# A change to a kernel

A Trainium2 kernel in raw Bass. Each change is traced through the code before it is run; then its result is given, and at the end why.

## The inputs

From the reference program:

~~~python
kernel_name = 'mk_conv_preact_d4_conv_nchw8_r4_adc212'
~~~

The reference program's inputs, by name, type and shape:

~~~text
x: float32 [2, 8, 256, 256]
L0_conv_w1: float32 [8, 256, 1024]
L0_conv_b1: float32 [8, 1024]
L0_conv_w2: float32 [8, 1024, 256]
L0_conv_b2: float32 [8, 256]
L1_conv_weight: float32 [8, 8, 3, 3]
L1_conv_bias: float32 [8]
L2_conv_w1: float32 [8, 256, 1024]
L2_conv_b1: float32 [8, 1024]
L2_conv_w2: float32 [8, 1024, 256]
L2_conv_b2: float32 [8, 256]
L3_conv_w1: float32 [8, 256, 1024]
L3_conv_b1: float32 [8, 1024]
L3_conv_w2: float32 [8, 1024, 256]
L3_conv_b2: float32 [8, 256]
~~~

## The kernel

This version passes the check below.

~~~python
from contextlib import ExitStack
import concourse.bass as bass
import concourse.mybir as mybir
F32 = mybir.dt.float32
F32R = mybir.dt.float32r
ALU = mybir.AluOpType
ACT = mybir.ActivationFunctionType
AX = mybir.AxisListType
B, C, N, D, H = 2, 8, 256, 256, 1024
PART = 128
DC = D // PART
NC = N // PART
TOK = B * N
HT = H // PART
NPAIR = C // 2
LAYERS = 3
BCOLS = C * HT + C * DC
GN_EPS = 1e-5
RING = 4
KS = 3
ROWS = PART // C
OUTR = ROWS - (KS - 1)
NBLK = -(-D // OUTR)
LASTROW = D + 2 - ROWS
NP = N + 2
DP = D + 2
TILES = -(-NBLK // 2)
CRING = 3
STORED = [-(-PART // OUTR), NBLK - 1, NBLK]
def pieces_back():
    pieces = []
    for k in range(NBLK):
        d, end = OUTR * k, min(OUTR * (k + 1), D)
        j = d - LASTROW + 1 if k == NBLK - 1 else 1
        while d < end:
            c = d // PART
            n = min(end, (c + 1) * PART) - d
            if pieces and n == OUTR and pieces[-1][3] == OUTR and pieces[-1][4] == c:
                k0, blocks, j0, nj, c, p0 = pieces.pop()
                pieces.append((k0, blocks + 1, j0, nj, c, p0))
            else:
                pieces.append((k, 1, j, n, c, d % PART))
            d, j = d + n, j + n
    return pieces
HALVED = (C - 1, C)
def units(E):
    return 2 * HT if isinstance(E, int) and E in HALVED else HT
def slots(E, layer=None):
    return HT * (E + sum(E > h for h in HALVED)) if isinstance(E, int) else HT * E + (2 * HT if layer else 0)
def evicts(E, layer=None):
    return DC * (E + sum(E > h for h in HALVED)) if isinstance(E, int) else DC * E + (2 * DC if layer else 0)
ONE_BATCH = {7: 0, 8: 1, 9: 0, 10: 1}
def batches(J):
    return (ONE_BATCH[J],) if isinstance(J, int) and J in ONE_BATCH else tuple(range(B))
def jobs_weighed(J, late):
    return B * J - sum(J > j for j in ONE_BATCH) if isinstance(J, int) else B * J - (len(ONE_BATCH) if late else 0)
USUAL = dict(sums=0, aggregate=1, mean=3, deviate=3, variance=5, eps=6, scale=7)
def jobs_of(P, ee, f):
    if not isinstance(P, int):
        if f == 0:
            return [(2 * P + ee, USUAL, 2 * P - 2 if ee else 2 * P + 2, P - 1 if ee else NPAIR)]
        return [] if ee else [(P + 7, USUAL, 2 * (P - NPAIR * f) + 2, NPAIR)]
    E = 2 * P + ee
    if E == 0:
        return [(1, dict(sums=4, aggregate=5, mean=6, deviate=6, variance=7), 2, NPAIR)]
    if E == 1:
        return [(1, dict(eps=0, scale=1), 2, NPAIR)]
    if E == 7:
        return [(6, USUAL, 4, 2),
                (7, dict(sums=10, aggregate=11, mean=12, deviate=12, variance=13, eps=13, scale=14), 6, 3)]
    if E == 8:
        return [(10, dict(sums=4, aggregate=4, mean=6, deviate=6, variance=7, eps=7, scale=7), 0, NPAIR),
                (11, dict(sums=9, aggregate=10, mean=11, deviate=11, variance=12, eps=13, scale=15), 2, NPAIR)]
    if P >= 5 and ee == 0 and P + 1 < LAYERS * NPAIR:
        return [(P + 7, USUAL, (2 * P + 2) % C, NPAIR)]
    return []
def job_for(P, f):
    if isinstance(P, int):
        return {0: 0, 1: 1, 2: 2, 3: 4, 4: 10}.get(P, P + 6)
    return P if f == 0 else P + 6
def known(value):
    return value if isinstance(value, int) else -1
def norms_of(P, ee, f):
    E = 2 * P + ee
    if isinstance(P, int) and E in HALVED:
        return {} if E == C - 1 else {7: (E, 1, 10), 10: (E + 1, 0, 9), 12: (E + 1, 1, 10)}
    if isinstance(P, int) and E == LAYERS * C - 1:
        return {}
    if ee and f == 0 and not isinstance(P, int):
        J = 2 * P
    else:
        J = job_for(P + 1 if ee else P, f)
    return {2: (E + 1, 0, J), 4: (E + 1, 1, J)}
def split_at(P, ee, t):
    E = 2 * P + ee
    if isinstance(P, int):
        if E == LAYERS * C - 1:
            return None
        if E == C:
            return t - 4 if 4 <= t < 12 else None
    return t if t < HT else None
def build(nc, x, w1, b1, w2, b2, cw, cb, out):
    x1_dram = nc.dram_tensor("x1_scratch", (C, DP, TOK), F32, kind="Internal").ap()
    x2_dram = nc.dram_tensor("x2_scratch", (B, NBLK, ROWS, C, N), F32, kind="Internal").ap()
    with ExitStack() as ctx:
        def sb(name, shape, dt=F32, where=ctx):
            return where.enter_context(nc.sbuf_tensor(name, shape, dt))
        def bank(name):
            return ctx.enter_context(nc.psum_tensor(name, [PART, 512], F32))
        def sem(name):
            return ctx.enter_context(nc.semaphore(name))
        XT = sb("XT", [PART, DC, B, C, N])
        with ExitStack() as use:
            W1raw = sb("W1raw", [PART, DC, H], F32, use)
            W2raw = sb("W2raw", [PART, HT, D], F32, use)
        with ExitStack() as use:
            Ch = sb("Ch", [PART, CRING, 2, NP], F32R, use)
            Cl = sb("Cl", [PART, CRING, 2, NP], F32R, use)
        sb("W_region", [PART, DC * H + HT * D])
        W1h = sb("W1h", [PART, 2, DC, H], F32R)
        W1l = sb("W1l", [PART, 2, DC, H], F32R)
        W2h = sb("W2h", [PART, 2, HT, D], F32R)
        W2l = sb("W2l", [PART, 2, HT, D], F32R)
        XN = sb("XN", [PART, B, DC, N])
        Xh = sb("Xh", [PART, 2, DC, B, N], F32R)
        Xl = sb("Xl", [PART, 2, DC, B, N], F32R)
        ident = sb("ident", [PART, PART])
        ones_mean = sb("ones_mean", [PART, PART])
        half = sb("half", [PART, B])
        bias_rows = sb("bias_rows", [BCOLS, LAYERS, PART])
        BT = sb("BT", [PART, LAYERS * BCOLS])
        BN = sb("BN", [PART, B, 2, 6])
        MV = sb("MV", [PART, B, 2])
        MEAN = sb("MEAN", [PART, B])
        DM = sb("DM", [PART, B])
        Q = sb("Q", [PART, B])
        VE = sb("VE", [PART, B])
        RS = sb("RS", [PART, B])
        ST = sb("ST", [PART, NPAIR + 1, 2 * B])
        CST = sb("CST", [PART, 2 * B])
        conv_rep = sb("conv_rep", [PART, C, KS * KS])
        conv_out = sb("conv_out", [PART, C * KS * KS])
        conv_bias = sb("conv_bias", [PART, 1])
        conv_mean = sb("conv_mean", [PART, 1])
        conv_abs = sb("conv_abs", [PART, C * KS * KS])
        conv_sum = sb("conv_sum", [PART, 1])
        conv_neg = sb("conv_neg", [PART, C, KS * KS])
        conv_sign = sb("conv_sign", [PART, C, KS * KS])
        diag = sb("diag", [PART, KS, C, ROWS])
        mask = sb("mask", [PART, KS, ROWS])
        band_tap = sb("band_tap", [PART, KS, C, ROWS])
        band_sum = sb("band_sum", [PART, C, ROWS])
        BAND = sb("BAND", [PART, KS, C, ROWS], F32R)
        CN = sb("CN", [PART, 2, 2, NP])
        with ExitStack() as use:
            NAT = sb("NAT", [PART, NPAIR, B, 2, NC, D], F32, use)
        with ExitStack() as use:
            XFIN = sb("XFIN", [PART, 2, DC, B, N], F32, use)
            OUTT = sb("OUTT", [PART, B, NC, D], F32, use)
        XC = sb("XC", [PART, B, NBLK, NP])
        HR = sb("HR", [PART, 2, TOK])
        Hh = sb("Hh", [PART, RING, TOK], F32R)
        Hl = sb("Hl", [PART, RING, TOK], F32R)
        G1 = [bank(f"G1_{i}") for i in range(2)]
        ACC = [[bank(f"ACC_{i}_{m}") for m in range(DC)] for i in range(2)]
        STAT = bank("STAT")
        TR = bank("TR")
        ROT = [ACC[1][0], ACC[1][1], ACC[0][0], ACC[0][1]]
        x_in = [sem(f"x_in{g}") for g in range(NPAIR)]
        w1_in, w2_in, bias_in, conv_in = sem("w1_in"), sem("w2_in"), sem("bias_in"), sem("conv_in")
        consts, diag_zero = sem("consts"), sem("diag_zero")
        in_tr, in_evac_act, in_evac_dve = sem("in_tr"), sem("in_evac_act"), sem("in_evac_dve")
        bias_tr, bias_t = sem("bias_tr"), sem("bias_t")
        bn_done, mv_done, mean_mm, dm_done = sem("bn_done"), sem("mv_done"), sem("mean_mm"), sem("dm_done")
        q_done, var_mm, ve_done, rs_done, st_done = (sem("q_done"), sem("var_mm"), sem("ve_done"), sem("rs_done"),
                                                     sem("st_done"))
        whi, wlo = sem("whi"), sem("wlo")
        xn_done, xhi, xlo = sem("xn_done"), sem("xhi"), sem("xlo")
        g1_done, gelu_done, hhi, hlo, g2_done = (sem("g1_done"), sem("gelu_done"), sem("hhi"), sem("hlo"),
                                                 sem("g2_done"))
        evicted = sem("evicted")
        prep = sem("prep")
        x1_out, xc_in = sem("x1_out"), sem("xc_in")
        x1_last = [sem(f"x1_last{b}") for b in range(B)]
        xc_last = [sem(f"xc_last{b}") for b in range(B)]
        cst_done, pads = sem("cst_done"), sem("pads")
        cn_done, chi, clo, conv_mm, cscaled, cadded = (sem("cn_done"), sem("chi"), sem("clo"), sem("conv_mm"),
                                                       sem("cscaled"), sem("cadded"))
        x2_out = [[sem(f"x2_out{b}_{n}") for n in range(len(STORED))] for b in range(B)]
        x2_in = [sem(f"x2_in{b}") for b in range(B)]
        out_tr, out_evac = sem("out_tr"), sem("out_evac")
        out_st = [sem(f"out_st{b}") for b in range(B)]
        block = ctx.enter_context(nc.Block())
        def wait(eng, s, value):
            if not isinstance(value, int) or value > 0:
                eng.wait_ge(s, value)
        def acc(E, ee, b):
            return ACC[(ee + b) % 2]
        def batch_of(E, t):
            return t // HT if units(E) > HT else None
        def width(b):
            return TOK if b is None else N
        @block.sync
        def _(sp):
            def load_x(g):
                for b in range(B):
                    sp.dma_start(NAT[:, g, b], x[b, 2 * g:2 * g + 2].rearrange("e (c p) d -> p e c d", p=PART)
                                 ).then_inc(x_in[g], 16)
            def load_w1(f, e, E):
                wait(sp, wlo, 8 * E - 4)
                sp.dma_start(W1raw[:], w1[f][e].rearrange("(c p) h -> p c h", p=PART)).then_inc(w1_in, 16)
            def load_w2(f, e, E):
                wait(sp, wlo, 8 * E)
                sp.dma_start(W2raw[:], w2[f][e].rearrange("(t p) d -> p t d", p=PART)).then_inc(w2_in, 16)
            load_x(0)
            load_w1(0, 0, 0)
            for f in range(LAYERS):
                sp.dma_start(bias_rows[0:C * HT, f, :], b1[f].rearrange("e (t p) -> (e t) p", p=PART)
                             ).then_inc(bias_in, 16)
                sp.dma_start(bias_rows[C * HT:BCOLS, f, :], b2[f].rearrange("e (c p) -> (e c) p", p=PART)
                             ).then_inc(bias_in, 16)
            load_w2(0, 0, 0)
            load_x(1)
            load_w1(0, 1, 1)
            for i in range(C):
                sp.dma_start(conv_rep[i * ROWS:(i + 1) * ROWS], cw[:, i].rearrange("o a b -> o (a b)").unsqueeze(0)
                             .broadcast_to([ROWS, C, KS * KS])).then_inc(conv_in, 16)
            sp.dma_start(conv_out[:], cw.rearrange("o i a b -> o (i a b)").unsqueeze(1)
                         .broadcast_to([C, ROWS, C * KS * KS])).then_inc(conv_in, 16)
            sp.dma_start(conv_bias[:], cb.unsqueeze(1).unsqueeze(2).broadcast_to([C, ROWS, 1])
                         ).then_inc(conv_in, 16)
            load_x(2)
            load_w2(0, 1, 1)
            load_x(3)
            def store_x1(e, bs, done):
                sp.wait_ge(evicted, evicts(e + 1) - (DC if bs == (0,) else 0))
                cols = slice(bs[0] * N, (bs[-1] + 1) * N)
                rows = x1_dram[e, :, cols].rearrange("r (b n) -> r b n", n=N)
                for i, b in enumerate(bs):
                    sp.dma_start(rows[1:D + 1, i].rearrange("(c p) n -> p c n", p=PART), XT[:, :, b, e]
                                 ).then_inc(done, 16)
                sp.dma_start(rows[0:1], XT[0:1, 0, bs[0]:bs[-1] + 1, e]).then_inc(done, 16)
                sp.dma_start(rows[D + 1:DP], XT[PART - 1:PART, DC - 1, bs[0]:bs[-1] + 1, e]).then_inc(done, 16)
            def load_xc(e, bs, stored, value, done):
                if e == 0:
                    sp.wait_ge(in_tr, B * C)
                sp.wait_ge(stored, value)
                lo, mid, hi = e * ROWS, e * ROWS + OUTR, (e + 1) * ROWS
                last = NBLK - 1
                for b in bs:
                    rows = x1_dram[e, :, b * N:(b + 1) * N]
                    sp.dma_start(XC[lo:mid, b, 0:last, 1:N + 1],
                                 rows[0:OUTR * last].rearrange("(k j) n -> j k n", j=OUTR)).then_inc(done, 16)
                    sp.dma_start(XC[mid:hi, b, 0:last - 1, 1:N + 1],
                                 rows[OUTR:OUTR * last].rearrange("(k j) n -> j k n", j=OUTR)[0:KS - 1]
                                 ).then_inc(done, 16)
                    sp.dma_start(XC[mid:hi, b, last - 1, 1:N + 1], rows[OUTR * last:OUTR * last + KS - 1]
                                 ).then_inc(done, 16)
                    sp.dma_start(XC[lo:hi, b, last, 1:N + 1], rows[LASTROW:DP]).then_inc(done, 16)
            for E in range(2, C + 1):
                f, e = divmod(E, C)
                if E >= 3:
                    store_x1(E - 3, (0, 1), x1_out)
                load_w1(f, e, E)
                if E >= 3:
                    load_xc(E - 3, (0, 1), x1_out, 64 * (E - 2), xc_in)
                load_w2(f, e, E)
            store_x1(C - 2, (0, 1), x1_out)
            load_xc(C - 2, (0, 1), x1_out, 64 * (C - 1), xc_in)
            for b in range(B):
                store_x1(C - 1, (b,), x1_last[b])
                load_xc(C - 1, (b,), x1_last[b], 48, xc_last[b])
            def read_x2(b, n):
                sp.wait_ge(x2_out[b][n], 16 * (STORED[n] - (STORED[n - 1] if n else 0)))
                for k, blocks, j, nj, c, p0 in pieces_back():
                    if k < STORED[n] and (n == 0 or k >= STORED[n - 1]):
                        sp.dma_start(XT[p0:p0 + blocks * nj, c, b],
                                     x2_dram[b, k:k + blocks, j:j + nj].rearrange("k j o n -> k j (o n)")
                                     ).then_inc(x2_in[b], 16)
            for b in range(B):
                for i in range(TILES):
                    sp.wait_ge(cadded, b * TILES + i + 1)
                    for k in range(2 * i, min(2 * i + 2, NBLK)):
                        n = sum(k >= end for end in STORED)
                        sp.dma_start(x2_dram[b, k].rearrange("j o n -> o j n"), XC[:, b, k, 1:N + 1]
                                     ).then_inc(x2_out[b][n], 16)
                    if i == STORED[0] // 2 + 2:
                        read_x2(b, 0)
                for n in range(1, len(STORED)):
                    read_x2(b, n)
            load_w1(1, 1, C + 1)
            load_w2(1, 1, C + 1)
            with sp.Fori(2, C) as e:
                load_w1(1, e, C + e)
                load_w2(1, e, C + e)
            def store_out(e, b, n):
                wait(sp, out_evac, 2 * n - 1 + b)
                sp.dma_start(out[b, e].rearrange("(c p) d -> p c d", p=PART), OUTT[:, b]).then_inc(out_st[b], 16)
            with sp.Fori(0, 3) as e:
                load_w1(2, e, 2 * C + e)
                load_w2(2, e, 2 * C + e)
            with sp.Fori(3, C) as e:
                load_w1(2, e, 2 * C + e)
                store_out(e - 3, 0, e - 2)
                load_w2(2, e, 2 * C + e)
                store_out(e - 3, 1, e - 2)
            for e in range(C - 3, C):
                for b in range(B):
                    store_out(e, b, e + 1)
            for b in range(B):
                sp.wait_ge(out_st[b], 16 * C)
        @block.gpsimd
        def _(pool):
            nc.gpsimd.memset(ident[:], 0.0).then_inc(diag_zero, 1)
            nc.gpsimd.memset(ones_mean[:], 1.0 / PART).then_inc(consts, 1)
            nc.gpsimd.memset(half[:], -0.5).then_inc(consts, 1)
            nc.gpsimd.memset(diag[:], 0.0).then_inc(diag_zero, 1)
            pool.wait_ge(diag_zero, 1)
            nc.gpsimd.affine_select(out=ident[:], in_=ident[:], compare_op=ALU.not_equal, fill=1.0, base=0,
                                    pattern=[[-1, PART]], channel_multiplier=1).then_inc(consts, 1)
            pool.wait_ge(diag_zero, 2)
            for kw in range(KS):
                nc.gpsimd.affine_select(out=diag[:, kw], in_=diag[:, kw], compare_op=ALU.not_equal, fill=1.0,
                                        base=1 - kw, pattern=[[-ROWS, C], [-1, ROWS]], channel_multiplier=1
                                        ).then_inc(consts, 1)
            def rstd(J, bs=slice(0, B)):
                wait(pool, ve_done, J + 1)
                nc.gpsimd.tensor_tensor(RS[:, bs], VE[:, bs], half[:, bs], ALU.pow).then_inc(rs_done, 1)
            def normalise_tile(q):
                b, i = divmod(q, TILES)
                own = slice(2 * i, min(2 * i + 2, NBLK))
                wait(pool, clo, q - 1)
                nc.gpsimd.tensor_scalar(CN[:, q % 2, 0:own.stop - own.start], XC[:, b, own], CST[:, b:b + 1],
                                        CST[:, B + b:B + b + 1], ALU.mult, ALU.add).then_inc(cn_done, 1)
            with pool.Fori(0, 7) as J:
                rstd(J)
            rstd(7, slice(0, 1))
            for q in range(B * TILES):
                if q % TILES == 0:
                    pool.wait_ge(cst_done, NPAIR + q // TILES)
                    pool.wait_ge(pads, 2 + 2 * (q // TILES))
                normalise_tile(q)
                if q == 7:
                    rstd(8, slice(1, 2))
                if q == 19:
                    rstd(9, slice(0, 1))
            rstd(10, slice(1, 2))
            with pool.Fori(11, 3 + 4 * NPAIR - 1) as J:
                rstd(J)
        @block.scalar
        def _(act):
            def x_evac(i):
                e, b = divmod(i, B)
                act.wait_ge(in_tr, i + 1)
                src = ROT[i] if i < 4 else TR
                nc.scalar.activation(XT[:, :, b, e], src[:].rearrange("p (c n) -> p c n", c=DC), ACT.Copy
                                     ).then_inc(in_evac_act, 1)
            def w_hi(E, par, k, layer):
                if k < 4:
                    wait(act, w1_in, 16 * (E + 1))
                    wait(act, g1_done, slots(E - 1, layer))
                    c, hh = divmod(k, 2)
                    at = slice(hh * 512, hh * 512 + 512)
                    dst, src = W1h[:, par, c, at], W1raw[:, c, at]
                else:
                    wait(act, w2_in, 16 * (E + 1))
                    wait(act, g2_done, slots(E - 1, layer))
                    at = slice(2 * (k - 4), 2 * (k - 4) + 2)
                    dst, src = W2h[:, par, at], W2raw[:, at]
                nc.scalar.activation(dst, src, ACT.Copy).then_inc(whi, 1)
            def norm(E, par, e, b, J, layer):
                wait(act, st_done, J + 1)
                wait(act, xlo, 2 * E + b - 1)
                at = XT[:, :, b, e] if isinstance(e, int) else XT[:, :, b, bass.ds(e, 1)]
                nc.scalar.activation(XN[:, b], at, ACT.Identity, bias=ST[:, NPAIR, B + b:B + b + 1],
                                     scale=ST[:, NPAIR, b:b + 1]).then_inc(xn_done, 1)
                wait(act, xn_done, 2 * E + b + 1)
                wait(act, g1_done, slots(E - 1, layer))
                nc.scalar.activation(Xh[:, par, :, b], XN[:, b], ACT.Copy).then_inc(xhi, 1)
            def gelu(E, t, func, col, layer):
                s, n = slots(E, layer) + t, width(batch_of(E, t))
                wait(act, g1_done, s + 1)
                wait(act, hlo, s - 1)
                nc.scalar.activation(HR[:, t % 2, 0:n], G1[t % 2][:, 0:n], func, bias=BT[:, bass.ds(col, 1)]
                                     ).then_inc(gelu_done, 1)
                wait(act, gelu_done, s + 1)
                wait(act, g2_done, s - RING + 1)
                nc.scalar.activation(Hh[:, t % RING, 0:n], HR[:, t % 2, 0:n], ACT.Copy).then_inc(hhi, 1)
            def out_evac_step(E, b):
                n = E - 2 * C
                wait(act, out_tr, 2 * n + b + 1)
                wait(act, out_st[b], 16 * n)
                nc.scalar.activation(OUTT[:, b].rearrange("p c d -> p (c d)"), TR[:], ACT.Copy
                                     ).then_inc(out_evac, 1)
            def pair(P, f, func):
                for ee in range(2):
                    E, e = 2 * P + ee, 2 * (P - NPAIR * f) + ee
                    norms = norms_of(P, ee, f)
                    for t in range(units(E)):
                        gelu(E, t, func, BCOLS * f + HT * e + t % HT, f)
                        k = split_at(P, ee, t)
                        if k is not None:
                            w_hi(E + 1, 1 - ee, k, f)
                        if t in norms:
                            En, b, J = norms[t]
                            en = En % C if isinstance(En, int) else e + 1
                            norm(En, En % 2 if isinstance(En, int) else 1 - ee, en, b, J, f)
                        if known(E) == 0 and t in (0, 2):
                            x_evac(4 + t)
                        if known(E) == 1 and t % 2 == 0:
                            x_evac(8 + t)
                        if f == 2 and t in (5, 7):
                            if not isinstance(P, int) or E > 2 * C:
                                out_evac_step(E - 1, (t - 5) // 2)
            for i in (0, 2):
                x_evac(i)
            for k in range(4):
                w_hi(0, 0, k, 0)
            for b in range(B):
                norm(0, 0, 0, b, 0, 0)
            for k in range(4, 8):
                w_hi(0, 0, k, 0)
            act.wait_ge(bias_t, 1)
            pair(0, 0, ACT.Gelu_apprx_tanh)
            with act.Fori(1, 3) as P:
                pair(P, 0, ACT.Gelu_apprx_tanh)
            pair(3, 0, ACT.Gelu_apprx_tanh)
            act.wait_ge(prep, 4 + KS)
            act.wait_ge(wlo, 8 * (C + 1))
            for q in range(B * TILES + 2):
                if q < B * TILES:
                    w = 1 if q % TILES == TILES - 1 else 2
                    wait(act, cn_done, q + 1)
                    wait(act, conv_mm, q - CRING + 1)
                    nc.scalar.activation(Ch[:, q % CRING, 0:w], CN[:, q % 2, 0:w], ACT.Copy).then_inc(chi, 1)
                if q >= 2:
                    w = N if (q - 2) % TILES == TILES - 1 else 2 * N
                    wait(act, conv_mm, q - 1)
                    bank_q = ROT[(q - 2) % 4][:, 0:w]
                    nc.scalar.activation(bank_q, bank_q, ACT.Identity, bias=conv_bias[:, 0:1],
                                         scale=conv_mean[:, 0:1]).then_inc(cscaled, 1)
                if q == 20:
                    norm(C, 0, 0, 0, 9, 1)
            pair(4, 1, ACT.Gelu_apprx_tanh)
            with act.Fori(5, 7) as P:
                pair(P, 1, ACT.Gelu_apprx_tanh)
            pair(7, 1, ACT.Gelu_apprx_tanh)
            pair(8, 2, ACT.Gelu)
            with act.Fori(9, 11) as P:
                pair(P, 2, ACT.Gelu)
            pair(11, 2, ACT.Gelu)
            for b in range(B):
                out_evac_step(3 * C - 1, b)
        @block.vector
        def _(dve):
            def x_evac(i):
                e, b = divmod(i, B)
                dve.wait_ge(in_tr, i + 1)
                src = ROT[i] if i < 4 else TR
                nc.vector.tensor_copy(XT[:, :, b, e], src[:].rearrange("p (c n) -> p c n", c=DC)
                                      ).then_inc(in_evac_dve, 1)
            def sums(J, e):
                for b in batches(J):
                    for i in range(2):
                        at = XT[:, :, b, e + i] if isinstance(e, int) else XT[:, :, b, bass.ds(e + i, 1)]
                        nc.vector.bn_stats(BN[:, b, i], at).then_inc(bn_done, 1)
            def sums_done(J, late=False):
                wait(dve, bn_done, 2 * (jobs_weighed(J, late) + len(batches(J))))
            def aggregate(J):
                for b in batches(J):
                    nc.vector.bn_aggr(MV[:, b], BN[:, b].rearrange("p i s -> p (i s)")).then_inc(mv_done, 1)
            def deviate(J):
                bs = batches(J)
                own = slice(bs[0], bs[-1] + 1)
                wait(dve, mean_mm, J + 1)
                nc.vector.tensor_copy(MEAN[:, own], STAT[:, own])
                nc.vector.tensor_tensor(DM[:, own], MV[:, own, 0], STAT[:, own], ALU.subtract).then_inc(dm_done, 1)
                wait(dve, dm_done, J + 1)
                for b in bs:
                    nc.vector.scalar_tensor_tensor(Q[:, b:b + 1], DM[:, b:b + 1], DM[:, b:b + 1], MV[:, b, 1:2],
                                                   ALU.mult, ALU.add).then_inc(q_done, 1)
            def add_eps(J):
                bs = batches(J)
                wait(dve, var_mm, J + 1)
                nc.vector.tensor_scalar(VE[:, bs[0]:bs[-1] + 1], STAT[:, B + bs[0]:B + bs[-1] + 1], GN_EPS, None,
                                        ALU.add).then_inc(ve_done, 1)
            def scale_shift(J, slot):
                bs = batches(J)
                own = slice(bs[0], bs[-1] + 1)
                wait(dve, rs_done, J + 1)
                at = slice(slot, slot + 1) if isinstance(slot, int) else bass.ds(slot, 1)
                nc.vector.tensor_copy(ST[:, at, own], RS[:, own].unsqueeze(1))
                nc.vector.scalar_tensor_tensor(ST[:, at, B + bs[0]:B + bs[-1] + 1], MEAN[:, own].unsqueeze(1), -1.0,
                                               RS[:, own].unsqueeze(1), ALU.mult, ALU.mult).then_inc(st_done, 1)
            def w_lo(E, par, k):
                wait(dve, whi, 8 * E + k + 1)
                if k < 4:
                    c, hh = divmod(k, 2)
                    at = slice(hh * 512, hh * 512 + 512)
                    dst, src, high = W1l[:, par, c, at], W1raw[:, c, at], W1h[:, par, c, at]
                else:
                    at = slice(2 * (k - 4), 2 * (k - 4) + 2)
                    dst, src, high = W2l[:, par, at], W2raw[:, at], W2h[:, par, at]
                nc.vector.tensor_tensor(dst, src, high.bitcast(F32), ALU.subtract).then_inc(wlo, 1)
            def x_lo(E, par, b):
                wait(dve, xhi, 2 * E + b + 1)
                nc.vector.tensor_tensor(Xl[:, par, :, b], XN[:, b], Xh[:, par, :, b].bitcast(F32), ALU.subtract
                                        ).then_inc(xlo, 1)
            def h_lo(E, t, layer):
                n = width(batch_of(E, t))
                wait(dve, hhi, slots(E, layer) + t + 1)
                nc.vector.tensor_tensor(Hl[:, t % RING, 0:n], HR[:, t % 2, 0:n],
                                        Hh[:, t % RING, 0:n].bitcast(F32), ALU.subtract).then_inc(hlo, 1)
            def evict(E, par, e, f, b=None):
                wait(dve, g2_done, slots(E, f) + (HT if b is None else (b + 1) * HT))
                if f == 2:
                    wait(dve, out_tr, 2 * (E - 2 * C) - 2)
                n = width(b)
                for m in range(DC):
                    bs = slice(0, B) if b is None else slice(b, b + 1)
                    at = XT[:, m, bs, e] if isinstance(e, int) else XT[:, m, bs, bass.ds(e, 1)]
                    dst = XFIN[:, par, m] if f == 2 else at
                    nc.vector.scalar_tensor_tensor(
                        dst, acc(E, par, b or 0)[m][:, 0:n].rearrange("p (b n) -> p b n", n=N),
                        BT[:, bass.ds(BCOLS * f + C * HT + DC * e + m, 1)],
                        at, ALU.add, ALU.add).then_inc(evicted, 1)
            def to_partitions(g, b):
                own = slice(g * PART // NPAIR, (g + 1) * PART // NPAIR)
                cols = slice(0, 2 * B) if b is None else slice(b, 2 * B, B)
                nc.vector.tensor_copy(CST[own, cols], ST[own, g, cols]).then_inc(cst_done, 1)
            def double_edges(b):
                dve.wait_ge(xc_in, 16 * 8 * (C - 1))
                dve.wait_ge(xc_last[b], 16 * 4)
                nc.vector.tensor_copy(XC[:, b, :, 0:1], XC[:, b, :, 1:2]).then_inc(pads, 1)
                nc.vector.tensor_copy(XC[:, b, :, NP - 1:NP], XC[:, b, :, N:N + 1]).then_inc(pads, 1)
            def pair(P, f):
                for ee in range(2):
                    E, e = 2 * P + ee, 2 * (P - NPAIR * f) + ee
                    jobs, norms = jobs_of(P, ee, f), norms_of(P, ee, f)
                    for t in range(units(E)):
                        for J, steps, src, slot in jobs:
                            if steps.get("aggregate") == t and steps["sums"] != t:
                                sums_done(J, f > 0)
                        if t == 2 and not (known(E) in (0, C)):
                            if known(E) == 2 * C:
                                evict(E - 1, 1 - ee, C - 1, 1)
                            elif known(E) == C + 1:
                                evict(C, 0, 0, 1, 1)
                            else:
                                evict(E - 1, 1 - ee, e - 1, f)
                        if t == HT + 2:
                            evict(E, ee, e, f, 0)
                        h_lo(E, t, f)
                        k = split_at(P, ee, t)
                        if k is not None:
                            w_lo(E + 1, 1 - ee, k)
                        for J, steps, src, slot in jobs:
                            if steps.get("sums") == t:
                                if known(E) == 0:
                                    dve.wait_ge(in_evac_act, 4)
                                    dve.wait_ge(in_evac_dve, 4)
                                if known(E) == C:
                                    dve.wait_ge(x2_in[1], 16 * len(pieces_back()))
                                if known(J) == 7:
                                    dve.wait_ge(evicted, evicts(C) - DC)
                                elif f == 0 and ee:
                                    wait(dve, evicted, evicts(2 * P, 0))
                                elif known(P) == 7 or f == 2:
                                    wait(dve, evicted, evicts(2 * P - 4, 1))
                                sums(J, src)
                            if steps.get("aggregate") == t:
                                if steps["sums"] == t:
                                    sums_done(J, f > 0)
                                aggregate(J)
                            if steps.get("deviate") == t:
                                deviate(J)
                            if steps.get("eps") == t:
                                add_eps(J)
                            if steps.get("scale") == t:
                                if not (f == 0 and ee and known(E) != 1) and known(J) != 10:
                                    wait(dve, xn_done, 2 * (2 * P + 1) + 2)
                                scale_shift(J, slot)
                        if t in norms:
                            En, b, J = norms[t]
                            x_lo(En, En % 2 if isinstance(En, int) else 1 - ee, b)
                        if known(E) == 0 and t in (1, 3):
                            x_evac(4 + t)
                        if known(E) == 1 and t % 2 == 1:
                            x_evac(8 + t)
                        if known(E) == C - 1 and t == HT:
                            dve.wait_ge(st_done, 7)
                            for g in range(NPAIR - 1):
                                to_partitions(g, None)
                        if known(E) == C - 1 and t == 14:
                            dve.wait_ge(st_done, 8)
                            to_partitions(NPAIR - 1, 0)
            for i in (1, 3):
                x_evac(i)
            dve.wait_ge(in_evac_act, 2)
            dve.wait_ge(in_evac_dve, 2)
            sums(0, 0)
            sums_done(0)
            aggregate(0)
            deviate(0)
            add_eps(0)
            scale_shift(0, NPAIR)
            for k in range(4):
                w_lo(0, 0, k)
            for b in range(B):
                x_lo(0, 0, b)
            dve.wait_ge(bias_tr, LAYERS)
            nc.vector.tensor_copy(BT[:], TR[:, 0:LAYERS * BCOLS]).then_inc(bias_t, 1)
            for k in range(4, 8):
                w_lo(0, 0, k)
            dve.wait_ge(bias_t, 1)
            pair(0, 0)
            dve.wait_ge(conv_in, 16 * (C + 2))
            dve.wait_ge(consts, 3 + KS)
            nc.vector.tensor_scalar(conv_neg[:], conv_rep[:], 0.0, None, ALU.is_lt).then_inc(prep, 1)
            nc.vector.scalar_tensor_tensor(conv_abs[:], conv_out[:], -1.0, conv_out[:], ALU.mult, ALU.max,
                                           accum_out=conv_sum[:]).then_inc(prep, 1)
            for kw in range(KS):
                nc.vector.tensor_reduce(mask[:, kw], diag[:, kw].rearrange("p c j -> p j c"), AX.X, ALU.add
                                        ).then_inc(prep, 1)
            dve.wait_ge(prep, 2 + KS)
            nc.vector.scalar_tensor_tensor(conv_sign[:], conv_rep[:], 0.0, conv_neg[:], ALU.is_gt, ALU.subtract
                                           ).then_inc(prep, 1)
            nc.vector.tensor_scalar(conv_mean[:], conv_sum[:], 1.0 / (C * KS * KS), None, ALU.mult).then_inc(prep, 1)
            dve.wait_ge(prep, 4 + KS)
            done = 4 + KS
            sign = conv_sign[:].rearrange("p o (a b) -> p a o b", a=KS)
            for kh in range(KS):
                for kw in range(KS):
                    nc.vector.tensor_tensor(band_tap[:, kw],
                                            sign[:, kh, :, kw:kw + 1].broadcast_to([PART, C, ROWS]),
                                            mask[:, kw:kw + 1, :].broadcast_to([PART, C, ROWS]), ALU.mult
                                            ).then_inc(prep, 1)
                done += KS
                dve.wait_ge(prep, done)
                nc.vector.tensor_tensor(band_sum[:], band_tap[:, 0], band_tap[:, 1], ALU.add).then_inc(prep, 1)
                done += 1
                dve.wait_ge(prep, done)
                nc.vector.tensor_tensor(BAND[:, kh], band_sum[:], band_tap[:, 2], ALU.add).then_inc(prep, 1)
                done += 1
                dve.wait_ge(prep, done)
            dve.wait_ge(in_evac_act, B * C // 2)
            dve.wait_ge(in_evac_dve, B * C // 2)
            with dve.Fori(1, 3) as P:
                pair(P, 0)
            pair(3, 0)
            double_edges(0)
            for q in range(B * TILES + 2):
                if q < B * TILES:
                    w = 1 if q % TILES == TILES - 1 else 2
                    wait(dve, chi, q + 1)
                    nc.vector.tensor_tensor(Cl[:, q % CRING, 0:w], CN[:, q % 2, 0:w],
                                            Ch[:, q % CRING, 0:w].bitcast(F32), ALU.subtract).then_inc(clo, 1)
                if q >= 2:
                    b, i = divmod(q - 2, TILES)
                    own = slice(2 * i, min(2 * i + 2, NBLK))
                    w = own.stop - own.start
                    wait(dve, cscaled, q - 1)
                    at = XC[:, b, own, 1:N + 1]
                    nc.vector.tensor_tensor(at, ROT[(q - 2) % 4][:, 0:w * N].rearrange("p (k n) -> p k n", k=w),
                                            at, ALU.add).then_inc(cadded, 1)
                if q == 1:
                    evict(C - 1, 1, C - 1, 0, 1)
                if q == 2:
                    dve.wait_ge(evicted, evicts(C))
                    sums(8, C - 2)
                if q == 3:
                    sums_done(8)
                    aggregate(8)
                if q == 4:
                    deviate(8)
                if q == 6:
                    add_eps(8)
                if q == 8:
                    scale_shift(8, NPAIR - 1)
                    dve.wait_ge(st_done, 9)
                    to_partitions(NPAIR - 1, 1)
                    double_edges(1)
                if q == 16:
                    dve.wait_ge(x2_in[0], 16 * len(pieces_back()))
                    sums(9, 0)
                if q == 17:
                    sums_done(9)
                    aggregate(9)
                if q == 18:
                    deviate(9)
                if q == 19:
                    add_eps(9)
                    scale_shift(9, NPAIR)
                if q == 21:
                    x_lo(C, 0, 0)
            pair(4, 1)
            with dve.Fori(5, 7) as P:
                pair(P, 1)
            pair(7, 1)
            pair(8, 2)
            with dve.Fori(9, 11) as P:
                pair(P, 2)
            pair(11, 2)
            evict(3 * C - 1, 1, C - 1, 2)
        @block.tensor
        def _(pe):
            def x_transpose(i):
                e, b = divmod(i, B)
                if i % (2 * B) == 0:
                    pe.wait_ge(x_in[e // 2], 32)
                if i == 4:
                    pe.wait_ge(bias_t, 1)
                if i > 4:
                    pe.wait_ge(in_evac_dve if i % 2 == 0 else in_evac_act, (i + 1) // 2)
                dst = ROT[i] if i < 4 else TR
                for c in range(DC):
                    for r in range(NC):
                        at = c * N + r * PART
                        ins = nc.tensor.transpose(dst[:, at:at + PART],
                                                  NAT[:, e // 2, b, e % 2, r, c * PART:(c + 1) * PART], ident[:])
                ins.then_inc(in_tr, 1)
            def mean_over_partitions(J, late=False):
                bs = batches(J)
                wait(pe, mv_done, jobs_weighed(J, late) + len(bs))
                wait(pe, ve_done, J)
                nc.tensor.matmul(STAT[:, bs[0]:bs[-1] + 1], ones_mean[:], MV[:, bs[0]:bs[-1] + 1, 0], start=True,
                                 stop=True).then_inc(mean_mm, 1)
            def variance_over_partitions(J, late=False):
                bs = batches(J)
                wait(pe, q_done, jobs_weighed(J, late) + len(bs))
                nc.tensor.matmul(STAT[:, B + bs[0]:B + bs[-1] + 1], ones_mean[:], Q[:, bs[0]:bs[-1] + 1], start=True,
                                 stop=True).then_inc(var_mm, 1)
            def g1(E, ee, t, layer):
                b = batch_of(E, t)
                wait(pe, gelu_done, slots(E, layer) + t - 1)
                if t % HT == 0:
                    wait(pe, xlo, 2 * E + (2 if b is None else b + 1))
                    wait(pe, wlo, 8 * E + 4)
                t8 = t % HT
                col = slice(t8 * PART, (t8 + 1) * PART)
                parts = [(w, xx, c) for c in range(DC) for w, xx in ((W1l, Xh), (W1h, Xl), (W1h, Xh))]
                for n, (w, xx, c) in enumerate(parts):
                    rhs = xx[:, ee, c].rearrange("p b n -> p (b n)") if b is None else xx[:, ee, c, b]
                    ins = nc.tensor.matmul(G1[t % 2][:, 0:width(b)], w[:, ee, c, col], rhs,
                                           start=n == 0, stop=n == len(parts) - 1)
                ins.then_inc(g1_done, 1)
            def g2(E, ee, t, layer):
                b = batch_of(E, t)
                n, s, t8 = width(b), slots(E, layer) + t, t % HT
                banks = acc(E, ee, b or 0)
                wait(pe, hhi, s + 1)
                if t8 == 0:
                    wait(pe, wlo, 8 * E + 8)
                    last = known(E) == C + 1 or (known(E) == C - 1 and b == 1)
                    wait(pe, evicted, evicts(E, layer) if last else evicts(E - 1, layer))
                for m in range(DC):
                    col = slice(m * PART, (m + 1) * PART)
                    high = Hh[:, t % RING, 0:n]
                    nc.tensor.matmul(banks[m][:, 0:n], W2l[:, ee, t8, col], high, start=t8 == 0, stop=False)
                    nc.tensor.matmul(banks[m][:, 0:n], W2h[:, ee, t8, col], high, start=False, stop=False)
                wait(pe, hlo, s + 1)
                for m in range(DC):
                    col = slice(m * PART, (m + 1) * PART)
                    ins = nc.tensor.matmul(banks[m][:, 0:n], W2h[:, ee, t8, col], Hl[:, t % RING, 0:n],
                                           start=False, stop=t8 == HT - 1)
                ins.then_inc(g2_done, 1)
            def out_transpose(E, par, b):
                n = E - 2 * C
                wait(pe, evicted, evicts(E + 1, 2))
                wait(pe, out_evac, 2 * n + b)
                for r in range(NC):
                    for c in range(DC):
                        at = r * D + c * PART
                        ins = nc.tensor.transpose(TR[:, at:at + PART], XFIN[:, par, c, b, r * PART:(r + 1) * PART],
                                                  ident[:])
                ins.then_inc(out_tr, 1)
            def pair(P, f):
                for ee in range(2):
                    E = 2 * P + ee
                    jobs = jobs_of(P, ee, f)
                    for t in range(units(E)):
                        g1(E, ee, t, f)
                        if t >= 2:
                            g2(E, ee, t - 2, f)
                        elif not (known(E) in (0, C)):
                            g2(E - 1, 1 - ee, t + units(E - 1) - 2, f)
                        for J, steps, src, slot in jobs:
                            if steps.get("mean") == t:
                                mean_over_partitions(J, f > 0)
                            if steps.get("variance") == t:
                                variance_over_partitions(J, f > 0)
                        if known(E) == 0 and t < 4:
                            x_transpose(4 + t)
                        if known(E) == 1:
                            x_transpose(8 + t)
                        if f == 2 and t in (4, 6) and (not isinstance(P, int) or E > 2 * C):
                            out_transpose(E - 1, 1 - ee, t // 2 - 2)
            def drain(E, f):
                for t in (units(E) - 2, units(E) - 1):
                    g2(E, 1, t, f)
            pe.wait_ge(consts, 3)
            for i in range(4):
                x_transpose(i)
            mean_over_partitions(0)
            variance_over_partitions(0)
            pe.wait_ge(bias_in, 16 * 2 * LAYERS)
            for f in range(LAYERS):
                nc.tensor.transpose(TR[:, f * BCOLS:(f + 1) * BCOLS], bias_rows[:, f, :], ident[0:BCOLS, 0:BCOLS]
                                    ).then_inc(bias_tr, 1)
            pair(0, 0)
            with pe.Fori(1, 3) as P:
                pair(P, 0)
            pair(3, 0)
            drain(C - 1, 0)
            pe.wait_ge(prep, 4 + KS + KS * (KS + 2))
            for q in range(B * TILES):
                w = 1 if q % TILES == TILES - 1 else 2
                if q == 4:
                    mean_over_partitions(8)
                if q == 6:
                    variance_over_partitions(8)
                if q == 18:
                    mean_over_partitions(9)
                if q == 19:
                    variance_over_partitions(9)
                if q == 2:
                    pe.wait_ge(evicted, evicts(C))
                wait(pe, clo, q + 1)
                wait(pe, cadded, q - 3)
                parts = [(xx, kh) for kh in range(KS) for xx in (Cl, Ch)]
                for n, (xx, kh) in enumerate(parts):
                    ins = nc.tensor.matmul(ROT[q % 4][:, 0:w * N].rearrange("p (k n) -> p k n", k=w),
                                           BAND[:, kh].rearrange("p o j -> p (o j)"),
                                           xx[:, q % CRING, 0:w, kh:kh + N], start=n == 0, stop=n == len(parts) - 1)
                ins.then_inc(conv_mm, 1)
            pair(4, 1)
            with pe.Fori(5, 8) as P:
                pair(P, 1)
            pair(8, 2)
            with pe.Fori(9, 11) as P:
                pair(P, 2)
            pair(11, 2)
            drain(3 * C - 1, 2)
            for b in range(B):
                out_transpose(3 * C - 1, 1, b)
_INS = {"x": (B, C, N, D)}
for _l in ("L0", "L2", "L3"):
    _INS.update({f"{_l}_conv_w1": (C, D, H), f"{_l}_conv_b1": (C, H), f"{_l}_conv_w2": (C, H, D),
                 f"{_l}_conv_b2": (C, D)})
_INS.update({"L1_conv_weight": (C, C, KS, KS), "L1_conv_bias": (C,)})
def kernel(**inputs):
    import numpy as np
    import concourse.bacc as bacc
    from concourse.bass_utils import run_bass_kernel_spmd
    nc = bacc.Bacc("TRN2", target_bir_lowering=False, num_devices=1)
    arrays, t = {}, {}
    for name, shape in _INS.items():
        arrays[f"in_{name}"] = np.ascontiguousarray(inputs[name])
        t[name] = nc.dram_tensor(f"in_{name}", shape, F32, kind="ExternalInput").ap()
    out = nc.dram_tensor("out_x", (B, C, N, D), F32, kind="ExternalOutput").ap()
    layers = ("L0", "L2", "L3")
    build(nc, t["x"], *([t[f"{name}_conv_{p}"] for name in layers] for p in ("w1", "b1", "w2", "b2")),
          t["L1_conv_weight"], t["L1_conv_bias"], out)
    r = run_bass_kernel_spmd(nc, [arrays], core_ids=[0])
    return r.results[0]["out_x"]
~~~

## The check

Each version is built for the chip and then run in the instruction-level simulator with its race detector on. The run must end, and the outputs must be finite and agree with the reference within bounds. A version can fail by a data race, a semaphore race, a deadlock, NaN or inf, wrong values, a read of memory that it has not written, or a refusal by the build. The simulator fills memory that was never written with NaN and refuses most reads of bytes that still belong to an earlier tile. The race detector takes semaphore waits and drains, with what follows from them, as order. Queue order serves between TensorE's matmuls and transposes, except in the row-tile case below; on another engine it does not order a compute instruction's write after an earlier compute instruction's read, whatever the distance. It also counts as data races, when nothing orders them, two engines on one PSUM bank and 32-partition quadrant, reads included; two matmuls from different row tiles of one tiling mode into one bank and quadrant; and two Pool instructions in which different Q7 cores both read or both write the same 16 partitions, the cores being counted from each operand's start partition. A wait on an engine's compute instruction covers its earlier compute instructions. Most reads of SBUF or PSUM bytes last written under another tensor's name are refused, padding included.

## Change 1, to the kernel above

~~~diff
--- before.py
+++ after.py
@@ -127,6 +127,7 @@
         ident = sb("ident", [PART, PART])
         ones_mean = sb("ones_mean", [PART, PART])
         half = sb("half", [PART, B])
+        gelu_table = sb("gelu_table", [PART, B])
         bias_rows = sb("bias_rows", [BCOLS, LAYERS, PART])
         BT = sb("BT", [PART, LAYERS * BCOLS])
         BN = sb("BN", [PART, B, 2, 6])
@@ -200,6 +201,8 @@
             return t // HT if units(E) > HT else None
         def width(b):
             return TOK if b is None else N
+        def evacuated(i):
+            return (in_evac_dve, i // 2 - 2) if i % 2 == 0 else (in_evac_act, i // 2 + 3)
         @block.sync
         def _(sp):
             def load_x(g):
@@ -352,6 +355,8 @@
             def x_evac(i):
                 e, b = divmod(i, B)
                 act.wait_ge(in_tr, i + 1)
+                if i < 4:
+                    act.wait_ge(bn_done, i + 1)
                 src = ROT[i] if i < 4 else TR
                 nc.scalar.activation(XT[:, :, b, e], src[:].rearrange("p (c n) -> p c n", c=DC), ACT.Copy
                                      ).then_inc(in_evac_act, 1)
@@ -412,7 +417,9 @@
                         if f == 2 and t in (5, 7):
                             if not isinstance(P, int) or E > 2 * C:
                                 out_evac_step(E - 1, (t - 5) // 2)
-            for i in (0, 2):
+            act.wait_ge(consts, 2)
+            nc.scalar.activation(gelu_table[:], half[:], ACT.Gelu_apprx_tanh)
+            for i in range(4):
                 x_evac(i)
             for k in range(4):
                 w_hi(0, 0, k, 0)
@@ -456,8 +463,7 @@
             def x_evac(i):
                 e, b = divmod(i, B)
                 dve.wait_ge(in_tr, i + 1)
-                src = ROT[i] if i < 4 else TR
-                nc.vector.tensor_copy(XT[:, :, b, e], src[:].rearrange("p (c n) -> p c n", c=DC)
+                nc.vector.tensor_copy(XT[:, :, b, e], TR[:].rearrange("p (c n) -> p c n", c=DC)
                                       ).then_inc(in_evac_dve, 1)
             def sums(J, e):
                 for b in batches(J):
@@ -557,8 +563,8 @@
                         for J, steps, src, slot in jobs:
                             if steps.get("sums") == t:
                                 if known(E) == 0:
-                                    dve.wait_ge(in_evac_act, 4)
-                                    dve.wait_ge(in_evac_dve, 4)
+                                    for i in (7, 8):
+                                        dve.wait_ge(*evacuated(i))
                                 if known(E) == C:
                                     dve.wait_ge(x2_in[1], 16 * len(pieces_back()))
                                 if known(J) == 7:
@@ -594,17 +600,18 @@
                         if known(E) == C - 1 and t == 14:
                             dve.wait_ge(st_done, 8)
                             to_partitions(NPAIR - 1, 0)
-            for i in (1, 3):
-                x_evac(i)
-            dve.wait_ge(in_evac_act, 2)
-            dve.wait_ge(in_evac_dve, 2)
-            sums(0, 0)
+            for i in range(4):
+                e, b = divmod(i, B)
+                dve.wait_ge(in_tr, i + 1)
+                nc.vector.bn_stats(BN[:, b, e], ROT[i][:]).then_inc(bn_done, 1)
             sums_done(0)
             aggregate(0)
             deviate(0)
+            w_lo(0, 0, 0)
             add_eps(0)
+            w_lo(0, 0, 1)
             scale_shift(0, NPAIR)
-            for k in range(4):
+            for k in (2, 3):
                 w_lo(0, 0, k)
             for b in range(B):
                 x_lo(0, 0, b)
@@ -643,8 +650,8 @@
                 nc.vector.tensor_tensor(BAND[:, kh], band_sum[:], band_tap[:, 2], ALU.add).then_inc(prep, 1)
                 done += 1
                 dve.wait_ge(prep, done)
-            dve.wait_ge(in_evac_act, B * C // 2)
-            dve.wait_ge(in_evac_dve, B * C // 2)
+            for i in (B * C - 1, B * C):
+                dve.wait_ge(*evacuated(i))
             with dve.Fori(1, 3) as P:
                 pair(P, 0)
             pair(3, 0)
@@ -711,7 +718,7 @@
                 if i == 4:
                     pe.wait_ge(bias_t, 1)
                 if i > 4:
-                    pe.wait_ge(in_evac_dve if i % 2 == 0 else in_evac_act, (i + 1) // 2)
+                    pe.wait_ge(*evacuated(i))
                 dst = ROT[i] if i < 4 else TR
                 for c in range(DC):
                     for r in range(NC):
~~~

### Trace

1. The hunks, in order.
 - `gelu_table`, a new SBUF tensor of 8 bytes per partition.
 - `evacuated(i)`, a new (semaphore, value) helper.
 - Scalar `x_evac`: for `i < 4` an added wait `bn_done >= i + 1`.
 - Scalar prologue: a wait `consts >= 2`, a Gelu from `half` into `gelu_table`, then `x_evac(0..3)` instead of 0 and 2.
 - Vector `x_evac`: source is always `TR`.
 - Vector, E = 0 sums: waits through `evacuated(7)` and `evacuated(8)`.
 - Vector prologue: evacuations 1 and 3 and two `in_evac` waits are gone; `bn_stats` reads `ROT[i]`; `w_lo(0,0,0)` and `w_lo(0,0,1)` move up around `add_eps(0)`.
 - Vector before the pair loop: `evacuated(15)` and `evacuated(16)`.
 - Tensor `x_transpose`: `evacuated(i)` for i > 4.

2. Space and the new tensor. Growth is 8 bytes (a few more with padding), and later tensors shift together, so the overlay of `NAT` with `XFIN`, `OUTT` and `XC` keeps its form. `gelu_table` is written once and never read, so no stale read of it exists.

3. The Gelu instruction. It reads `half`. On the Pool queue `ones_mean` and then `half` give the first two `consts` increments. Could another increment make up the 2? The next one is `affine_select` on `ident`, queued after `half` on the same engine, so the count of 2 covers the memset of `half`. The operands are SBUF fp32 and the function is one the kernel already uses; bias and scale are left at defaults. The value at -0.5 is finite and goes nowhere.

4. `bn_stats` on PSUM. Old: `sums(0, 0)` put the statistics of `XT[:, :, b, e]` into `BN[:, b, e]`. New: i = 0,1,2,3 gives (e,b) = (0,0),(0,1),(1,0),(1,1), and `ROT[i][:]` holds the same 512 fp32 values in the order (c n). The destination is `BN[:, b, e]`, shape [128, 6]. VectorE may read fp32 PSUM. Four `bn_done` increments result; `sums_done(0)` waits for 2 * (0 + 2) = 4. The numbers agree.

5. PSUM banks. ACT and DVE both read `ROT[i]`, and the Trainium skill's PSUM page counts even two reads of one bank and quadrant as a collision. Can they overlap? DVE reads after `in_tr >= i + 1`; ACT reads after `bn_done >= i + 1`, whose (i+1)th increment belongs to exactly that `bn_stats`. At i = 0 ACT needs 1, at i = 3 it needs 4. The tensor engine meanwhile writes `ROT[i + 1]`, a different bank. The order holds.

6. Later reuse of those banks. `g2` of E = 0 starts in `ACC[0]` = `ROT[2]`, `ROT[3]` after `hhi >= 1`. That increment follows all four `x_evac` on the ACT queue, and these followed the DVE reads. E = 1 uses `ACC[1]` later still. Evacuations 1 and 3, formerly on DVE, are therefore covered too.

7. `XT` from writer to reader. The removed waits `in_evac_act >= 2` and `in_evac_dve >= 2` used to order the evacuation before `st_done`, hence before `norm(0, ...)`. Now ACT writes `XT[:, :, b, 0]` in `x_evac(0)` and `x_evac(1)` and reads it in `norm`, with no ACT wait on `in_evac_act`. The kernel's own `wait(act, xn_done, ...)` before reading `XN` shows that such same-engine reads are given a wait here. Is the read unordered?
 `norm` waits `st_done >= 1`. Before that on DVE stands `w_lo(0, 0, 0)`, which waits `whi >= 1`. That increment is `w_hi(0, 0, 0, 0)`, queued on ACT behind all four `x_evac`, and a wait on an engine's compute instruction covers its earlier compute instructions. DVE then runs `add_eps(0)` -> `ve_done` -> Pool's `rs_done` -> `scale_shift(0)` -> `st_done` -> `norm`. The chain starts after the evacuations and ends at the read, so the moved `w_lo` restores the order. The e = 1 reads come later behind the same chain.

8. Deadlock in the prologue. PE issues four transposes, DVE takes each in turn, ACT follows by `bn_done`. DVE then does aggregate and deviate with PE's mean. At `w_lo(0,0,0)` DVE waits for ACT's first `w_hi`, which needs `w1_in >= 16` (first load, no wait on DVE) and the earlier evacuations, already released by `bn_done`. `w_lo(0,0,1)` needs `whi >= 2`; ACT issues k = 0..3 before it stops at `norm`. PE's variance matmul needs only `q_done`, given before the first `w_lo`. No cycle appears.

9. `wlo` order. The sequence stays k = 0,1,2,3, then 4..7 after the `BT` copy, so `load_w1` of E = 1 at `wlo >= 4` and `load_w2` at 8 still mean the same writes. The raw weights are not overwritten early.

10. Evacuation counts. ACT now does 0..3 plus 4,6,...,14: 10 in all. DVE does 5,7,...,15: 6 in all.
 - i = 5: `in_evac_act >= 5`, evacuation 4 is the fifth.
 - i = 6: `in_evac_dve >= 1`, evacuation 5.
 - i = 10: `in_evac_dve >= 3`, evacuations 5, 7, 9.
 - i = 15: `in_evac_act >= 10`, evacuation 14.
 Each names transposition i - 1, the previous user of `TR`. i = 4 still waits on `bias_t`.

11. Reads that rest on those counts. At E = 0, t = 4, sums of job 1 read e = 2, 3, that is i = 4..7: `evacuated(7)` is ACT 6 (through 6), `evacuated(8)` is DVE 2 (5 and 7). DVE issued 5 and 7 at t = 1 and 3, so the wait can be met. Before the loop, `evacuated(15)` is ACT 10 and `evacuated(16)` is DVE 6, exactly the totals.

12. The Vector `x_evac` is now called only for i >= 5, so dropping the `ROT` branch loses nothing.

13. Weighing. The riskiest new access is ACT's `norm` reading `XT` after ACT's own evacuation, with the old waits gone; `wait(dve, whi, 8 * E + k + 1)` in the moved `w_lo(0, 0, 0)` closes it. The shared bank reads are closed by the `bn_done` wait, and the counts fit at both ends. The residual doubt is the default bias of the added Gelu. A pass is forecast.

Verdict before the run: it passes the check (chance of passing: 90 in 100).

### Result

The version passed the check.

## Why change 1 passed

A near version failed with a data race:

~~~text
PsumBankConflict: PSUM bank conflict (core 0): Activation READ(ACC_1_0) and the earlier DVE READ(ACC_1_0) both use PSUM bank 4, partitions 0-31, and nothing orders them: the earlier instruction is DVE instruction #1 and engine Activation is only synchronized with DVE instructions through #0.
Prior Instruction I-2874 : DVE BNStats wait:S[in_tr]>=1 out=[dt.float32@BN_set:[[24, 128], [1, 6]]] in=[dt.float32@ACC_1_0_set:[[512, 128], [1, 512]]]  update:S[bn_done]++1
[cut]
~~~

From that version to this one:

~~~diff
--- before.py
+++ after.py
@@ -356,4 +356,6 @@
                 e, b = divmod(i, B)
                 act.wait_ge(in_tr, i + 1)
+                if i < 4:
+                    act.wait_ge(bn_done, i + 1)
                 src = ROT[i] if i < 4 else TR
                 nc.scalar.activation(XT[:, :, b, e], src[:].rearrange("p (c n) -> p c n", c=DC), ACT.Copy
~~~

The change lets two engines read each of four PSUM banks. DVE runs `nc.vector.bn_stats(BN[:, b, e], ROT[i][:])` as soon as `in_tr >= i + 1`, and ACT evacuates the same `ROT[i]` after that same increment. Nothing else orders the two early on, so both reads could fall in one bank and quadrant at once. The added lines `if i < 4:` and `act.wait_ge(bn_done, i + 1)` close this: DVE issues one `bn_stats` per i, so increment i + 1 of `bn_done` is the completion of exactly the reader of `ROT[i]`.

The near version differs only by lacking those two lines. Its message names the pair: the DVE `BNStats` that waits `S[in_tr]>=1` and reads `ACC_1_0`, which is `ROT[0]`, and an ACT read of `ACC_1_0`, "and nothing orders them". The rule, that reads against reads in one bank and quadrant count, stands in the message and in the Trainium skill's PSUM page.

The second tight place is `XT`: the removed `in_evac` waits had ordered the evacuation before `norm`. The moved `w_lo(0, 0, 0)` waits for `whi`, an ACT increment behind all four evacuations, and precedes `scale_shift(0, NPAIR)`, whose `st_done` `norm` awaits.

On a chip. No chip run of this version is shown, and a pass in the simulator leaves that open.

The trace in hindsight. The forecast was right. Step 5 decided it: it matched each `bn_done` count to the `bn_stats` of the same bank, and the near run confirms that exact pair. Step 7 closed the `XT` read through `whi` and `st_done`; the pass agrees. Recounted: ACT evacuates 4 + 6 = 10, DVE 6, `sums_done(0)` waits for 4, `evacuated(5)` is ACT 5 and `evacuated(15)` is ACT 10, all as traced. The result settles the doubt of step 13 about the Gelu's default bias as far as the simulator goes; that doubt was a guess, since the builder's default is not printed.

To carry over. When a change makes a second engine read a PSUM bank that another engine also reads, check for a wait that orders the two reads bank by bank. Where evacuation waits are dropped, look for the chain that still puts the SBUF write before its readers.
